# A change to a kernel

A Trainium2 kernel in raw Bass. Each change is traced through the code before it is run; then its result is given, and at the end why.

## The inputs

From the reference program:

~~~python
kernel_name = 'mk_decoder_preln_d1_seqx_r4_a7e439'
~~~

The reference program's inputs, by name, type and shape:

~~~text
x: float32 [4, 512, 512]
itok_BxS_13_99985: int32 [4, 512]
ctx_2048: float32 [4, 512, 512]
L0_attn_Wqk: float32 [512, 512]
L0_attn_bqk: float32 [512]
L0_attn_Wv: float32 [512, 512]
L0_attn_bv: float32 [512]
L0_attn_Wu: float32 [512, 512]
L0_attn_bu: float32 [512]
L0_attn_Wo: float32 [512, 512]
L0_attn_bo: float32 [512]
L0_attn_ln_g: float32 [512]
L0_attn_ln_b: float32 [512]
L0_ffn_W_up: float32 [2048, 512]
L0_ffn_W_gate: float32 [2048, 512]
L0_ffn_W_down: float32 [512, 2048]
~~~

## The kernel

This version passes the check below. Parts that the changes do not touch are left out, as marked.

~~~python
from contextlib import ExitStack
import numpy as np
import concourse.bass as bass
from concourse import mybir
ALU = mybir.AluOpType
ACT = mybir.ActivationFunctionType
AX = mybir.AxisListType
F32 = mybir.dt.float32
F16 = mybir.dt.float16
BF16 = mybir.dt.bfloat16
I32 = mybir.dt.int32
P = 128
B, S, D = 4, 512, 512
FF = 2048
K = D // P
T = S // P
NT = B * T
HD = 32
E = 4
VOCAB = 25000
STEPS = NT + E - 1
C = FF // P
CTX_SCALE = 256.0
HID_SCALE = 8.0
# ... lines 25 to 30 stand in the diff
        return es.enter_context(nc.sbuf_tensor(name, shape, dt))
    def sem(name):
        return es.enter_context(nc.semaphore(name))
    x_v = x.rearrange("b (t p) d -> p (b t) d", p=P)
    tok_v = itok.rearrange("b (t p) -> p (b t)", p=P)
# ... lines 36 to 42 left out
    xs_dram = nc.dram_tensor("sorted_tokens", (NT * P, D), F32, kind="Internal").ap()
    x1_dram = nc.dram_tensor("sorted_residual", (NT * P, D + 1), F32, kind="Internal").ap()
    xs_v = xs_dram.rearrange("(c p) d -> p c d", p=P)
    x1_v = x1_dram.rearrange("(c p) d -> p c d", p=P)
    rows = sb("rows", [P, NT, D + 1])
    w_att = sb("w_att", [P, 4, 2, K, D], F16)
    w_moe = sb("w_moe", [P, E, 2, K, D], F16)
    region = sb("region", [P, 6, T, D])
    stage = sb("stage", [P, 2, T, D])
    nrm = sb("nrm", [P, T, D])
    n2 = sb("n2", [P, T, D])
    tmp = sb("tmp", [P, 2, D])
    tmpA = sb("tmpA", [P, 2, D])
    late = sb("late", [P, 2, FF])
# ... lines 57 to 64 left out
    st = [sb(f"st{i}", [P, T, 6]) for i in range(3)]
    mv = [sb(f"mv{i}", [P, T, 2]) for i in range(3)]
# ... lines 67 to 70 left out
    qs = sb("qs", [P, 3])
    thr = sb("thr", [P, 2, 3])
    hk = sb("hk", [P, 2])
    tok = sb("tok", [P, NT], I32)
    tokf = sb("tokf", [P, NT])
    last = sb("last", [P, E])
# ... lines 77 to 81 left out
    starts_i = sb("starts_i", [P, STEPS], I32)
    own = sb("own", [P, STEPS])
    step_expert = sb("step_expert", [1, STEPS], I32)
    step_tile = sb("step_tile", [1, STEPS], I32)
    step_off = sb("step_off", [1, STEPS], I32)
    resid = rows[:, :, 0:D]
    row_id = rows[:, :, :].bitcast(I32)[:, :, D:D + 1]
    xT = late[:, 0].bitcast(F16).rearrange("p (i k s) -> p i k s", i=2, k=K)
    a32 = late[:, 1, 0:2 * D].rearrange("p (i d) -> p i d", i=2)
    kvm = late[:, 1, 2 * D:3 * D].rearrange("p (k e) -> p k e", k=K)
    head_mask = late[:, 1, 3 * D:4 * D].rearrange("p (k e) -> p k e", k=K)
    rt = region[:, 5, 0, 0:(3 * E + 1 + E) * NT].rearrange("p (e c) -> p e c", c=NT)
    ge, member, before = rt[:, 0:E + 1], rt[:, E + 1:2 * E + 1], rt[:, 2 * E + 1:3 * E + 1]
    scan = region[:, 5, 1, 0:2 * E * NT].rearrange("p (i e c) -> p i e c", i=2, e=E)
    qT, kk, vv, uT, on = [region[:, i] for i in range(5)]
    aT = region[:, 5].rearrange("p a b -> p (a b)").bitcast(F16).rearrange("p (h k s) -> p h k s", h=2, k=K)
    tern = [region[:, 2 * i:2 * i + 2].rearrange("p a b c -> p (a b c)").bitcast(BF16)
            .rearrange("p (c n) -> p c n", c=C) for i in range(3)]
    signs = late[:, :, :].bitcast(BF16).rearrange("p q (s r d) -> p q s r d", s=2, r=T)
# ... lines 101 to 120 stand in the diff
        ident_made pool_const started scatter_out starts_made bias_added rs1_first rs1 rs_o rs_o_last rs2 rs2_last rs3
        w_hi w_lo ctx_mm ctx_hi ctx_lo abs_done abs_mm scale_step
        route_step route_pos steps_made route_mm route_read route_ready
        x_stat x_aggr x_norm t1_mm x_hi x_lo
# ... lines 125 to 132 stand in the diff
            eng.lower_val(value)
        eng.wait_ge(s["started"], 1)
        eng.wait_ge(s[name], value)
    block = es.enter_context(nc.Block())
    @block.sync
    def _(sp):
        for t in range(T):
            sp.dma_start(resid[:, t], x_v[:, t]).then_inc(s[f"x_first{t}"], 16)
        sp.dma_start(att_slot[0], att_v[0]).then_inc(s["att_in0"], 16)
        for i, v in enumerate((bqk, bu, ln_g, ln_b)):
            sp.dma_start(cols[:, i], column(v), allow_slow_non_contiguous=True).then_inc(s["cols_in"], 16)
        sp.dma_start(tok[:, :], tok_v, allow_slow_non_contiguous=True).then_inc(s["tok_in"], 16)
        for m in (1, 2, 3):
            sp.dma_start(att_slot[m], att_v[m]).then_inc(s[f"att_in{m}"], 16)
        sp.dma_start(bv_bc[:, :], bv.partition_broadcast(P)).then_inc(s["rows_in"], 16)
        sp.dma_start(bo_bc[:, :], bo.partition_broadcast(P)).then_inc(s["rows_in"], 16)
        sp.dma_start(resid[:, T:NT], x_v[:, T:NT]).then_inc(s["x_rest"], 16)
        def expert_weights(b):
            sp.dma_start(stage[:, 0], ctx_v[:, bass.ds(b, 1)].rearrange("p a r d -> p (a r) d")).then_inc(
                s["stage_in0"], 16)
        def summed_unit(b, j, slot):
            sp.dma_start(stage[:, slot], unit_v[j][:, bass.ds(b, 1)].rearrange("p a r d -> p (a r) d")).then_inc(
                s[f"stage_in{slot}"], 16)
        def weights(b, first):
            if first:
                sp.wait_ge(s["w_lo"], 1)
                expert_weights(b)
                sp.wait_ge(s["w_lo"], 2)
                summed_unit(b, 0, 1)
            else:
                sp.wait_ge(s["abs_done"], 3 * b - 1)
                expert_weights(b)
                sp.wait_ge(s["abs_done"], 3 * b)
                summed_unit(b, 0, 1)
            sp.wait_ge(s["ctx_mm"], 4 * b + 4)
            summed_unit(b, 1, 0)
            sp.wait_ge(s["abs_done"], 3 * b + 1)
# ... lines 170 to 173 left out
        def unit(g, j):
            sp.dma_start(unit_slot[j], unit_v[j][:, bass.ds(g, 1)].rearrange("p a r d -> p (a r) d")).then_inc(
                s[f"unit_in{j}"], 16)
        def sorted_tile(i):
            sp.dma_start(xs_slot[i % 3], xs_v[:, i]).then_inc(s[f"xs_in{i % 3}"], 16)
        def sorted_residual(b):
            sp.dma_start(rows[:, T * b:T * b + T], x1_v[:, T * b:T * b + T]).then_inc(s[f"x1_in{b}"], 16)
        sp.wait_ge(s["abs_done"], 3 * B - 1)
        unit(0, 0)
        sp.wait_ge(s["abs_done"], 3 * B)
        unit(0, 1)
        sp.wait_ge(s["t1_mm"], T * B)
        unit(0, 2)
        sp.wait_ge(s["scattered"], 16 * NT)
        for i in range(3):
            sorted_tile(i)
        sp.wait_ge(s["sign_b"], 1)
        unit(1, 0)
        sp.wait_ge(s["x1_sent"], 16 * NT)
        sorted_residual(0)
        sp.wait_ge(s["sign_b"], 2)
        unit(1, 1)
        sp.wait_ge(s["sign_b"], 3)
        unit(1, 2)
        for n in range(6):
            sp.wait_ge(s["tx_mm"], n + 1)
            sorted_tile(n + 3)
            if n % 2 == 0:
                sorted_residual(1 + n // 2)
            sp.wait_ge(s["sign_b"], n + 4)
            unit(2 + n // 3, n % 3)
# ... lines 205 to 218 stand in the diff
    def _(pool):
        pool.memset(ones[:, :], 1.0).then_inc(s["pool_const"], 1)
        pool.memset(halfs[:, :], -0.5).then_inc(s["pool_const"], 1)
        pool.wait_ge(s["pool_const"], 2)
# ... lines 223 to 227 left out
        def late_constants():
# ... lines 229 to 237 left out
            pool.iota(starts_i[:, :], pattern=[[P, STEPS]], base=0, channel_multiplier=0).then_inc(s["starts_made"], 1)
            pool.iota(lane_i[:, :], pattern=[[0, 1]], base=0, channel_multiplier=1).then_inc(s["starts_made"], 1)
            pool.iota(row_id.rearrange("p n o -> p (n o)"), pattern=[[P, NT]], base=0, channel_multiplier=1).then_inc(s["starts_made"], 1)
        def rsqrt(i, aggr, wait, tiles, done, k):
            wait_apart(pool, aggr, wait)
            pool.tensor_scalar(ve[i][:, tiles], mv[i][:, tiles, 1], LN_EPS, 0.0, ALU.add, ALU.add).then_inc(s[done], 1)
            pool.wait_ge(s[done], 2 * k + 1)
            pool.tensor_tensor(rs[i][:, tiles], ve[i][:, tiles], halfs[:, tiles], ALU.pow).then_inc(s[done], 1)
# ... lines 246 to 249 left out
        def scatter(b, t):
            pool.wait_ge(s["x2_norm"], T * b + t + 1)
            pool.indirect_dma_start(xs_dram, row_of(T * b + t), n2[:, t], None).then_inc(s["scattered"], 16)
# ... lines 253 to 255 left out
        def batch(b):
            pool.wait_ge(s["x_norm"], T * b + T)
            pool.wait_ge(s["v_bias"], T * b + 1)
            for t in range(T):
                pool.tensor_tensor(resid[:, T * b + t], resid[:, T * b + t], bo_bc[:, :], ALU.add).then_inc(s["bias_added"], 1)
# ... lines 261 to 278 left out
        def step_tables():
# ... lines 280 to 282 left out
            part = [sv[:, i] for i in range(6, 9)]
# ... lines 284 to 300 left out
            count_of(t4, tile, [float(S * m) for m in range(1, B)])
            made_by(pool.tensor_scalar(t4, t4, float(2 * K * S - S), 0.0, ALU.mult, ALU.add))
            made_by(pool.tensor_tensor(t4, t4, tile, ALU.add))
            made_by(pool.tensor_scalar(row, tile, 1.0 / P, 0.0, ALU.mult, ALU.add))
# ... lines 305 to 316 left out
        rsqrt_tile(2, "x2_aggr", T * (B - 1), 0, "rs2_last")
        for t in range(1, T):
            rsqrt_tile(2, "x2_aggr", T * (B - 1), t, "rs2_last")
            scatter(B - 1, t - 1)
# ... lines 321 to 341 stand in the diff
        def first_norm(b1, tiles=range(T)):
            for t in tiles:
                act.wait_ge(s["t1_mm"], T * b1 + t + 1)
                act.activation(xT[:, 0, :, t * P:(t + 1) * P], tr[t % 2].rearrange("p (k s) -> p k s", k=K),
                               ACT.Copy).then_inc(s["x_hi"], 1)
        def split(m):
            act.wait_ge(s[f"att_in{m}"], 16)
            act.activation(w_att[:, m, 0], att_slot[m], ACT.Copy).then_inc(s["w_hi"], 1)
        def ctx_hi(b, k):
            act.wait_ge(s["ctx_mm"], 4 * b + k + 1)
            act.activation(w_moe[:, bass.ds(b, 1), 0, k].rearrange("p a d -> p (a d)"), prep[:, :], ACT.Copy,
                           scale=CTX_SCALE).then_inc(s["ctx_hi"], 1)
        def affine(b, k):
# ... lines 355 to 357 left out
            act.activation(tmpA[:, k % 2], tr[k % 2][:, :], ACT.Identity, bias=cols[:, 3, k:k + 1],
                           scale=cols[:, 2, k:k + 1]).then_inc(s["n_aff"], 1)
        def gated_hi(b, k):
            act.wait_ge(s["a_mul"], K * b + k + 1)
            act.activation(aT[:, 0, k], a32[:, k % 2], ACT.Copy).then_inc(s["a_hi"], 1)
        def v_act(b, t):
            act.wait_ge(s["v_bias"], T * b + t + 1)
            act.activation(vv[:, t], vv[:, t], ACT.Silu).then_inc(s["v_act"], 1)
        def magnitudes(b, j):
            slot, n = ((1, 1), (0, 2), (1, 2))[j]
            act.wait_ge(s[f"stage_in{slot}"], 32 * b + 16 * n)
            act.activation(stage[:, slot], stage[:, slot], ACT.Abs,
                           accum_out=absacc[:, j, bass.ds(b, 1)]).then_inc(s["abs_done"], 1)
        def batch(b, first, last):
            for m in range(K):
# ... lines 373 to 375 left out
                act.activation(tmp[:, m % 2], acc[m % 2][:, :], ACT.Exp, bias=cols[:, 0, m:m + 1]).then_inc(s["q_exp"], 1)
# ... lines 377 to 398 left out
            for t in range(T):
                act.wait_ge(s["tk_mm"], T * b + t + 1)
                act.activation(kk[:, t], tr[t % 2][:, :], ACT.Copy).then_inc(s["k_copy"], 1)
# ... lines 402 to 424 left out
        def u_act(b, m):
            act.wait_ge(s["u_mm"], K * b + m + 1)
            act.activation(uT[:, m], acc[m % 2][:, :], ACT.Silu, bias=cols[:, 1, m:m + 1]).then_inc(s["u_act"], 1)
        def o_copies(b):
            act.wait_ge(s["tn_mm"], K * b)
            for t in range(T):
                act.wait_ge(s["o_mm"], T * b + t + 1)
                act.activation(on[:, t], o_ps[t % 2][:, :], ACT.Copy).then_inc(s["o_copy"], 1)
        def unit_copies(g, j):
            for r in range(T):
                act.wait_ge(s["unit_mm"], T * (3 * g + j) + r + 1)
                if j < 2:
                    dst, src = tern[j][:, bass.ds(T * g + r, 1)].rearrange("p a n -> p (a n)"), q_ps[r][:, :]
                else:
                    dst, src = tern[j][:, T * r:T * r + T, bass.ds(P * g, P)], q_ps[r].rearrange("p (c d) -> p c d", c=T)
                act.activation(dst, src, ACT.Copy).then_inc(s["unit_copy"], 1)
# ... lines 441 to 466 left out
        gated_hi(B - 1, 3)
        unit_copies(0, 0)
        unit_copies(0, 1)
        def xs_hi(i):
# ... lines 471 to 480 stand in the diff
            act.activation(sil, z_ps[:, :], ACT.Silu, scale=1.0 / CTX_SCALE).then_inc(s["z_act"], 1)
            if i + 1 < NT:
                xs_hi(i + 1)
            if i == 0:
                unit_copies(0, 2)
            elif i < 10:
                unit_copies(1 + (i - 1) // 3, (i - 1) % 3)
# ... lines 488 to 523 stand in the diff
            dve.bn_stats(st[i][:, t], src).then_inc(s[stat], 1)
        def aggregate(i, t, stat, n, aggr):
            wait_apart(dve, stat, n)
            dve.bn_aggr(mv[i][:, t], st[i][:, t]).then_inc(s[aggr], 1)
        def normalise(i, dst, src, t, done):
            dve.tensor_scalar(dst, src, mv[i][:, t, 0:1], rs[i][:, t:t + 1], ALU.subtract, ALU.mult).then_inc(s[done], 1)
        def x_tile(n):
            return resid[:, bass.ds(n, 1)].rearrange("p a d -> p (a d)")
        def first_stats(b1):
            for t in range(T):
                tile_stats(0, t, x_tile(T * b1 + t), "x_stat")
            for t in range(T):
                aggregate(0, t, "x_stat", T * b1 + T, "x_aggr")
        def first_norm(b1):
            dve.wait_ge(s["rs1"], 2 * b1)
            dve.wait_ge(s["t1_mm"], T * b1)
            for t in range(T):
                normalise(0, nrm[:, t], x_tile(T * b1 + t), t, "x_norm")
        def first_norm_lo(b1, tiles):
            for t in tiles:
                dve.wait_ge(s["x_hi"], T * b1 + t + 1)
                cut = slice(t * P, (t + 1) * P)
                dve.tensor_tensor(xT[:, 1, :, cut], tr[t % 2].rearrange("p (k s) -> p k s", k=K),
                                  xT[:, 0, :, cut], ALU.subtract).then_inc(s["x_lo"], 1)
        def split(m):
            dve.wait_ge(s["w_hi"], m + 1)
            dve.tensor_tensor(w_att[:, m, 1], att_slot[m], w_att[:, m, 0], ALU.subtract).then_inc(s["w_lo"], 1)
# ... lines 551 to 565 left out
        def routing_starts():
            dve.wait_ge(s["route_mm"], 2)
            route(dve.tensor_copy(scan[:, 0], kv_ps[:, 0:E * NT].rearrange("p (e c) -> p e c", e=E)))
            dve.tensor_tensor(before[:, :, :], kv_ps[:, E * NT:2 * E * NT].rearrange("p (e c) -> p e c", e=E),
                              scan[:, 0], ALU.subtract).then_inc(s["route_read"], 1)
# ... lines 571 to 610 left out
        def gated_mul(b, k, last=False):
# ... lines 612 to 646 left out
        def ctx_lo(b, k):
            dve.wait_ge(s["ctx_hi"], 4 * b + k + 1)
            hi = w_moe[:, bass.ds(b, 1), 0, k].rearrange("p a d -> p (a d)")
            lo = w_moe[:, bass.ds(b, 1), 1, k].rearrange("p a d -> p (a d)")
# ... lines 651 to 739 left out
        def signs_of(g, j):
# ... lines 741 to 744 left out
            else:
                dve.wait_ge(s["u_mm" if q == 0 else "o_mm"], NT)
            dve.tensor_scalar(signs[:, q % 2, 0], unit_slot[j], thr[:, 0, j:j + 1], None, ALU.is_gt).then_inc(s["sign_a"], 1)
            dve.tensor_scalar(signs[:, q % 2, 1], unit_slot[j], thr[:, 1, j:j + 1], -1.0, ALU.is_lt,
                              ALU.mult).then_inc(s["sign_b"], 1)
# ... lines 750 to 761 left out
        dve.tensor_reduce(abssum[:, :], absacc[:, :, :], AX.X, ALU.add).then_inc(s["scale_step"], 1)
# ... lines 763 to 771 left out
        dve.tensor_scalar(qs[:, :], prep[:, 0:3], 1.0 / (FF * D), Q_EPS, ALU.mult, ALU.add).then_inc(s["scale_step"], 1)
        dve.wait_ge(s["scale_step"], 2)
        dve.tensor_scalar(thr[:, 0], qs[:, :], 0.5, None, ALU.mult).then_inc(s["scale_step"], 1)
        dve.tensor_scalar(thr[:, 1], qs[:, :], -0.5, None, ALU.mult).then_inc(s["scale_step"], 1)
        dve.tensor_tensor(hk[:, 1:2], qs[:, 0:1], qs[:, 1:2], ALU.mult).then_inc(s["scale_step"], 1)
        dve.wait_ge(s["scale_step"], 5)
        dve.tensor_scalar(hk[:, 1:2], hk[:, 1:2], qs[:, 2:3], HID_SCALE, ALU.mult, ALU.mult).then_inc(s["scale_step"], 1)
        dve.reciprocal(hk[:, 0:1], qs[:, 0:1]).then_inc(s["scale_step"], 1)
        dve.wait_ge(s["scale_step"], 7)
        dve.tensor_scalar(hk[:, 0:1], hk[:, 0:1], 1.0 / HID_SCALE, None, ALU.mult).then_inc(s["scale_step"], 1)
# ... lines 782 to 793 left out
        def xs_lo(i):
            dve.wait_ge(s["xs_hi"], i + 1)
            hi, lo = (x3T[:, i // T, h, :, (i % T) * P:(i % T + 1) * P] for h in range(2))
            dve.tensor_tensor(lo, tx_ps.rearrange("p (k s) -> p k s", k=K), hi, ALU.subtract).then_inc(s["xs_lo"], 1)
        def y_add(i):
            tile = dve.value_load(step_tile[0:1, i:i + 1], min_val=0, max_val=NT - 1)
            dve.wait_ge(s["y_mm"], i + 1)
            dve.wait_ge(s["y_evac"], i)
            if i < NT and i % T == 0:
# ... lines 803 to 819 stand in the diff
            elif i < 10:
                signs_of(1 + (i - 1) // 3, (i - 1) % 3)
            dve.wait_ge(s["z_act"], i + 1)
            dve.wait_ge(s["h_hi"], i)
# ... lines 824 to 887 stand in the diff
            for i in range(4):
                mm = pe.transpose(dst[:, i * P:(i + 1) * P], src(i), ident[:, :])
            return mm
        def partial(dst, lhs, rhs, pairs, chunks, start, stop):
            steps = [(i, j, k) for k in chunks for i, j in pairs]
            for n, step in enumerate(steps):
                mm = pe.matmul(dst, lhs(*step), rhs(*step), start=(start and n == 0), stop=(stop and n == len(steps) - 1))
            return mm
        ones_b = ones[:, :].bitcast(BF16)
        def keep_busy(bank, n):
            for i in range(n):
                pe.matmul(bank[:, 0:P], ones_b[:, 0:P], ones_b[:, P:2 * P], start=True, stop=True)
        def product(dst, lhs, rhs):
            return partial(dst, lhs, rhs, PARTS, range(K), True, True)
        def first_norm(b1, tiles):
            for t in tiles:
# ... lines 904 to 906 left out
                elif not (isinstance(b1, int) and b1 == 0):
                    pe.wait_ge(s["k_copy"], T * b1 - 1 + t)
                transposes(tr[t % 2], lambda k: nrm[:, t, k * P:(k + 1) * P]).then_inc(s["t1_mm"], 1)
        def ctx_part(b, k):
            pe.wait_ge(s["ctx_lo"], 4 * b + k)
            transposes(prep, lambda r: stage[:, 0, r, k * P:(k + 1) * P]).then_inc(s["ctx_mm"], 1)
# ... lines 913 to 923 left out
        def project(b, bank_free):
# ... lines 925 to 927 left out
            for t in range(T):
# ... lines 929 to 936 left out
                dst = acc[t % 2][:, :]
                lhs, rhs = lambda i, j, k: aT[:, i, k, cut], lambda i, j, k: w_att[:, 3, j, k]
                if bank_free is None and t == 0:
                    for k in range(K):
                        pe.wait_ge(s["a_lo"], K * b + k + 1)
                        mm = partial(dst, lhs, rhs, PARTS, [k], k == 0, k == K - 1)
                    mm.then_inc(s["wo_mm"], 1)
                else:
                    product(dst, lhs, rhs).then_inc(s["wo_mm"], 1)
# ... lines 946 to 955 left out
        def batch(b, first, last):
            if not first:
                pe.wait_ge(s["x_lo"], T * b + T)
            for m in range(K):
# ... lines 960 to 964 left out
                dst = acc[m % 2][:, :]
# ... lines 966 to 1029 left out
            for m in range(K):
                cut = slice(m * P, (m + 1) * P)
                for t in range(T):
                    mm = pe.matmul(kv_ps[:, cut], kk[:, t, cut], vv[:, t, cut], start=(t == 0), stop=(t == T - 1))
# ... lines 1034 to 1037 left out
            for t in range(T):
# ... lines 1039 to 1043 left out
                for k in range(K):
                    cut = slice(k * P, (k + 1) * P)
                    mm = pe.matmul(o_ps[t % 2][:, cut], qT[:, k, t * P:(t + 1) * P], kvm[:, k], start=True, stop=True)
# ... lines 1047 to 1054 left out
        def unit_transposes(g, j):
            u = 3 * g + j
            pe.wait_ge(s["sign_b"], u + 1)
            for r in range(T):
                if u > 0:
                    pe.wait_ge(s["unit_copy"], T * (u - 1) + r + 1)
                for q in range(T):
                    cut = slice(q * P, (q + 1) * P)
                    for h in range(2):
                        mm = pe.matmul(q_ps[r][:, cut], signs[:, u % 2, h, r, cut], ident_b[:, :],
                                         start=(h == 0), stop=(h == 1))
                mm.then_inc(s["unit_mm"], 1)
# ... lines 1067 to 1086 left out
        pe.wait_ge(s["o_copy"], NT)
# ... lines 1088 to 1097 left out
        def first(i):
            w = weights_of(i)
            off = pe.value_load(step_off[0:1, i:i + 1], min_val=0, max_val=(B - 1) * 2 * K * S + S - P)
            pe.wait_ge(s["xs_lo"], min(i, NT - 1) + 1)
            pe.wait_ge(s["h_mul"], i)
            product(z_ps[:, :], lambda i, j, k: sorted_T[:, bass.ds(off + (i * K + k) * S, P)], w).then_inc(s["z_mm"], 1)
        def second(i):
            w = weights_of(i)
            pe.wait_ge(s["h_lo"], i + 1)
            pe.wait_ge(s["y_evac"], i)
            product(y_ps[:, :], lambda i, j, k: hT[:, i, k * P:(k + 1) * P], w).then_inc(s["y_mm"], 1)
        def expert_step(i):
            first(i)
            if i + 1 < NT:
                xs_transpose(i + 1)
            if i > 0:
                second(i - 1)
            if i == 0:
                unit_transposes(0, 2)
            elif i < 10:
                unit_transposes(1 + (i - 1) // 3, (i - 1) % 3)
            pe.wait_ge(s["h_mul"], i + 1)
            pe.wait_ge(s["h_lo"], i)
            transposes(th_ps, lambda k: h32[:, k * P:(k + 1) * P]).then_inc(s["th_mm"], 1)
        pe.wait_ge(s["route_ready"], 3)
# ... lines 1123 to 1189 stand in the diff
        'L0_ffn_W_down']
def kernel(**inputs):
    import concourse.bacc as _bacc
    from concourse.bass_utils import run_bass_kernel_spmd as _run
    nc = _bacc.Bacc("TRN2", target_bir_lowering=False, num_devices=1)
# ... lines 1195 to 1199 left out
    args.append(nc.dram_tensor("out_0_dram", (B, S, D), F32, kind="ExternalOutput").ap())
# ... lines 1201 to 1203 left out
~~~

## The check

Each version is built for the chip and then run in the instruction-level simulator with its race detector on. The run must end, and the outputs must be finite and agree with the reference within bounds. A version can fail by a data race, a semaphore race, a deadlock, NaN or inf, wrong values, a read of memory that it has not written, or a refusal by the build. The simulator fills memory that was never written with NaN and refuses most reads of bytes that still belong to an earlier tile.

## Change 1, to the kernel above

~~~diff
--- before.py
+++ after.py
@@ -25,6 +25,7 @@
 LN_EPS = 1e-5
 Q_EPS = 1e-8
 PARTS = ((0, 0), (1, 0), (0, 1))
+READ = (2, 1, 2, 3, 5, 6, 7)
 def decoder(nc, x, itok, ctx_w, Wqk, bqk, Wv, bv, Wu, bu, Wo, bo, ln_g, ln_b, W_up, W_gate, W_down, out):
     es = ExitStack()
     def sb(name, shape, dt=F32):
@@ -101,20 +102,32 @@
     sorted_T = w_att[:].rearrange("p a b c d -> p (a b c d)")
     x3T = w_att
     att_slot = [stage[:, 0], stage[:, 1], on, n2[:, :, :]]
-    out_slot = [stage[:, 0, t] for t in range(T)]
+    out_slot = [w_moe[:, 0].rearrange("p a b c -> p (a b c)").bitcast(F32).rearrange("p (t d) -> p t d", t=T)[:, t] for t in range(T)]
     unit_slot = [stage[:, 0], stage[:, 1], nrm[:, :, :]]
     xs_slot = [n2[:, i] for i in range(3)]
     sv = w_moe[:, E - 1, 0, 0].bitcast(F32)[:, 0:9 * STEPS].rearrange("p (i j) -> p i j", j=STEPS)
     sil, h32 = tmp[:, 0], tmp[:, 1]
-    x3h = nrm[:, 1].bitcast(F16).rearrange("p (i d) -> p i d", i=2)
     tA = tmpA[:].rearrange("p a b -> p (a b)").bitcast(F16).rearrange("p (i h n) -> p i h n", i=2, h=2)
     hT = tA[:, 1]
-    hid = tA
-    hid_late = n2[:, 0:2].rearrange("p a d -> p (a d)").bitcast(F16).rearrange("p (i h n) -> p i h n", i=2, h=2)
+    H = S // 2
+    x3_flat = nrm[:].rearrange("p a d -> p (a d)")
+    x3_part = x3_flat.rearrange("p (n s) -> p n s", s=H)
+    x3h = stage[:, 1].rearrange("p a d -> p (a d)").bitcast(F16)[:, 0:2 * 7 * H].rearrange("p (h n) -> p h n", h=2)
+    x3S = [w_att[:, 2 * i:2 * i + 2].rearrange("p a b c d -> p (a b c d)")[:, 0:2 * 7 * 2 * H] for i in range(2)]
+    x3S_in = [v.rearrange("p (h c s) -> p h c s", h=2, s=H) for v in x3S]
+    x3S_part = [v.rearrange("p (h n k s) -> p h n k s", h=2, n=7, k=2) for v in x3S]
+    sums_late = late[:, :, :].bitcast(BF16).rearrange("p i (j c n) -> p i j c n", j=2, c=C // 2)
+    sums_stage = stage[:, 0].rearrange("p a d -> p (a d)").bitcast(BF16).rearrange("p (j c n) -> p j c n", j=2, c=C // 2)
+    top, bottom = slice(0, C // 2), slice(C // 2, C)
+    A11, A12, A21, A22 = [[tern[j][:, c, k] for j in range(2)] for c in (top, bottom) for k in (slice(0, D // 2), slice(D // 2, D))]
+    S1, S2, S3, S4 = [sums_late[:, 0, j] for j in range(2)], [sums_late[:, 1, j] for j in range(2)], A21, [sums_stage[:, j] for j in range(2)]
+    u11, u21, u12, u22 = [n2[:, i] for i in range(4)]
+    g11, g21, g12, g22 = tmp[:, 0], tmp[:, 1], tmpA[:, 0], tmpA[:, 1]
+    hid = w_moe[:, 1].rearrange("p a b c -> p (a b c)").rearrange("p (u h q s) -> p u h q s", u=4, h=2, q=2)
     ps = [es.enter_context(nc.psum_tensor(f"bank{i}", [P, 512], F32)) for i in range(8)]
     acc, tr, kv_ps, o_ps, prep = ps[0:2], ps[2:4], ps[4], ps[5:7], ps[7]
     z_ps, y_ps, tx_ps, th_ps, q_ps = ps[0], ps[1], ps[2], ps[3], ps[4:8]
-    ffy_ps, up_ps, gate_ps = ps[0:4], ps[4], ps[5]
+    ffy_ps, wk_ps = ps[0:4], ps[4:8]
     names = """x_first0 x_first1 x_first2 x_first3 x_rest cols_in rows_in tok_in att_in0 att_in1 att_in2
         att_in3 stage_in0 stage_in1 scattered x1_sent x1_in0 x1_in1 x1_in2 x1_in3 xs_in0 xs_in1 xs_in2 unit_in0 unit_in1 unit_in2
         out_done0 out_done1 out_done2 out_done3
@@ -125,8 +138,8 @@
         q_mm q_exp q_clip q_elu tn_mm n_aff a_mul a_hi a_lo v_mm v_bias v_act wo_mm x1_done
         x2_stat x2_aggr x2_norm tk_mm k_copy u_mm u_act kv_mm kv_evac o_mm o_copy o_stat o_aggr o_norm
         tx_mm xs_hi xs_lo z_mm z_act h_mul th_mm h_hi h_lo y_mm y_evac sign_a sign_b unit_mm unit_copy
-        x3_stat x3_aggr x3_norm x3_hi x3_lo x3_in
-        up_mm gate_mm up_act hid_mul hid_hi hid_lo down_mm down_last out_made""".split()
+        x3_stat x3_aggr x3_norm x3_sum x3_hi x3_lo x3_hi_in x3_lo_in up_sums gate_sums
+        up_mm up_add up_act gate_mm gate_add hid_mul hid_hi hid_lo down_mm out_made""".split()
     s = {n: sem(n) for n in names}
     def wait_apart(eng, name, value):
         if not isinstance(value, int):
@@ -205,14 +218,19 @@
         for i in range(9, NT):
             sp.wait_ge(s["tx_mm"], i - 2)
             sorted_tile(i)
-        def x3_turned(b):
-            for t in range(T):
-                sp.wait_ge(s["x3_lo"], T * b + t + 1)
-                sp.dma_start_transpose(
-                    out=x3T[:, b, :, :, t * P:(t + 1) * P].rearrange("p i k s -> p (i k) s"),
-                    in_=x3h.rearrange("p i d -> p (i d)")).then_inc(s["x3_in"], 16)
+        def x3_turned(b, p):
+            for h in range(2):
+                sp.wait_ge(s["x3_lo" if h else "x3_hi"], 2 * b + p + 1)
+                sp.dma_start_transpose(out=x3S_in[b % 2][:, h, :, p * P:(p + 1) * P], in_=x3h[:, h]).then_inc(
+                    s["x3_lo_in" if h else "x3_hi_in"], 16)
+        sp.wait_ge(s["z_mm"], 11)
         for b in range(B):
-            x3_turned(b)
+            if b == 1:
+                sp.wait_ge(s["z_mm"], STEPS)
+            elif b > 1:
+                sp.wait_ge(s["gate_mm"], 7 * T * (b - 1))
+            for p in range(2):
+                x3_turned(b, p)
         for t in range(T):
             sp.wait_ge(s[f"out_done{t}"], 16 * B)
     @block.gpsimd
@@ -321,21 +339,52 @@
         scatter(B - 1, T - 1)
         pool.memset(halfs[:, :], -0.5).then_inc(s["scatter_out"], 1)
         scatter_residual(B - 1)
-        def third_rsqrt(i):
-            rsqrt(0, "x3_aggr", i + 1, slice(0, 1), "rs3", i)
+        def third_rsqrt(k):
+            rsqrt(0, "x3_aggr", 2 * k + 2, slice(2 * (k % 2), 2 * (k % 2) + 2), "rs3", k)
+        def x3_lo(k):
+            pool.wait_ge(s["x3_hi"], k + 1)
+            if k > 0:
+                pool.wait_ge(s["x3_lo_in"], 16 * k)
+            pool.tensor_tensor(x3h[:, 1], x3_flat[:, 0:7 * H], x3h[:, 0], ALU.subtract).then_inc(s["x3_lo"], 1)
+        def gate_sum(dst, a, b, op, n):
+            if n > 0:
+                pool.wait_ge(s["gate_sums"], n)
+            pool.tensor_tensor(dst, a, b, op).then_inc(s["gate_sums"], 1)
         def send_out(b):
             for t in range(T):
                 pool.wait_ge(s["out_made"], T * b + t + 1)
                 pool.indirect_dma_start(out_rows, bass.IndirectOffsetOnAxis(ap=row_id[:, T * b + t], axis=0),
                                         out_slot[t], None).then_inc(s[f"out_done{t}"], 16)
-        for t in range(T):
-            third_rsqrt(t)
+        def hid_lo(n, q, u, g):
+            pool.wait_ge(s["hid_hi"], 4 * n + q + 1)
+            pool.tensor_tensor(hid[:, u, 1].rearrange("p q s -> p (q s)"), g, hid[:, u, 0].rearrange("p q s -> p (q s)"),
+                               ALU.subtract).then_inc(s["hid_lo"], 1)
+        third_rsqrt(0)
+        third_rsqrt(1)
+        pool.wait_ge(s["unit_copy"], 12 * T)
+        gate_sum(S1[1], A21[1], A22[1], ALU.add, 0)
+        x3_lo(0)
+        gate_sum(S3[1], A11[1], A21[1], ALU.subtract, 1)
+        gate_sum(S2[1], S1[1], A11[1], ALU.subtract, 2)
+        x3_lo(1)
+        gate_sum(S4[1], A12[1], S2[1], ALU.subtract, 3)
+        def group(b, t):
+            n = T * b + t
+            if n < NT - 1:
+                hid_lo(n, 0, 0, g11)
+                hid_lo(n, 1, 3, g22)
+            if b + 1 < B and t % 2 == 0:
+                third_rsqrt(2 * b + 2 + t // 2)
+            if b + 1 < B and t % 2 == 1:
+                x3_lo(2 * b + 2 + t // 2)
+            if n < NT - 1:
+                hid_lo(n, 2, 1, g21)
+                hid_lo(n, 3, 2, g12)
+            if t == 0 and b > 0:
+                send_out(b - 1)
         for b in range(B):
             for t in range(T):
-                if b + 1 < B:
-                    third_rsqrt(T * (b + 1) + t)
-                if t == 0 and b > 0:
-                    send_out(b - 1)
+                group(b, t)
         send_out(B - 1)
     @block.scalar
     def _(act):
@@ -471,10 +520,11 @@
             act.wait_ge(s["tx_mm"], i + 1)
             act.activation(x3T[:, i // T, 0, :, (i % T) * P:(i % T + 1) * P], tx_ps.rearrange("p (k s) -> p k s", k=K),
                            ACT.Copy).then_inc(s["xs_hi"], 1)
-        def x3_hi(i):
-            act.wait_ge(s["x3_norm"], i + 1)
-            act.wait_ge(s["x3_in"], 16 * i)
-            act.activation(x3h[:, 0], nrm[:, 0], ACT.Copy).then_inc(s["x3_hi"], 1)
+        def x3_hi(k):
+            act.wait_ge(s["x3_sum"], 4 * k + 4)
+            if k > 0:
+                act.wait_ge(s["x3_hi_in"], 16 * k)
+            act.activation(x3h[:, 0], x3_flat[:, 0:7 * H], ACT.Copy).then_inc(s["x3_hi"], 1)
         def expert_step(i):
             act.wait_ge(s["z_mm"], i + 1)
             act.wait_ge(s["h_mul"], i)
@@ -488,36 +538,37 @@
             act.wait_ge(s["th_mm"], i + 1)
             act.wait_ge(s["y_mm"], i)
             act.activation(hT[:, 0], th_ps[:, :], ACT.Copy).then_inc(s["h_hi"], 1)
-            if 14 <= i < 14 + T:
-                x3_hi(i - 14)
+            if i in (11, 14):
+                x3_hi((i - 11) // 3)
         xs_hi(0)
         for i in range(STEPS):
             expert_step(i)
-        def group(b, t, first, nxt, ends=False):
-            for cc in range(4):
-                cf = C * b + 4 * t + cc
-                act.wait_ge(s["up_mm"], cf + 1)
-                act.wait_ge(s["hid_mul"], cf)
-                act.activation(sil, up_ps[:, :], ACT.Silu, scale=qs[:, 0:1]).then_inc(s["up_act"], 1)
-                act.wait_ge(s["hid_mul"], cf + 1)
-                if not (first and cc < 2) and not (ends and cc >= 2):
-                    act.wait_ge(s["down_mm"], cf - 1)
-                if first and cc == 1:
-                    act.wait_ge(s["y_mm"], STEPS)
-                dst = hid_late if ends and cc >= 2 else hid
-                act.activation(dst[:, cc % 2, 0], h32, ACT.Copy).then_inc(s["hid_hi"], 1)
-                if nxt and cc == 2:
-                    x3_hi(T * (b + 1) + t)
-        def batch3(b, first, nxt):
-            group(b, 0, first, nxt)
-            with act.Fori(1, T if nxt else T - 1) as t:
-                group(b, t, False, nxt)
-            if not nxt:
-                group(b, T - 1, False, False, True)
-        batch3(0, True, True)
-        with act.Fori(1, B - 1) as b:
-            batch3(b, False, True)
-        batch3(B - 1, False, False)
+        def silu(n, q, dst, src):
+            act.activation(dst, src, ACT.Silu, scale=qs[:, 0:1]).then_inc(s["up_act"], 1)
+        def hid_hi(n, q, u, g):
+            act.wait_ge(s["hid_mul"], 4 * n + q + 1)
+            if n > 0:
+                act.wait_ge(s["down_mm"], 4 * n - 4 + (1, 3, 2, 4)[q])
+            act.activation(hid[:, u, 0].rearrange("p q s -> p (q s)"), g, ACT.Copy).then_inc(s["hid_hi"], 1)
+        def group(b, t):
+            n = T * b + t
+            act.wait_ge(s["up_add"], 7 * n + 2)
+            silu(n, 0, u11, u11)
+            act.wait_ge(s["up_add"], 7 * n + 5)
+            silu(n, 1, u22, u22)
+            act.wait_ge(s["up_add"], 7 * n + 6)
+            silu(n, 2, u21, u21)
+            act.wait_ge(s["up_add"], 7 * n + 7)
+            silu(n, 3, u12, u12)
+            hid_hi(n, 0, 0, g11)
+            if b + 1 < B and t % 2 == 1:
+                x3_hi(2 * b + 2 + t // 2)
+            hid_hi(n, 1, 3, g22)
+            hid_hi(n, 2, 1, g21)
+            hid_hi(n, 3, 2, g12)
+        for b in range(B):
+            for t in range(T):
+                group(b, t)
     @block.vector
     def _(dve):
         def tile_stats(i, t, src, stat):
@@ -803,17 +854,35 @@
                 dve.wait_ge(s[f"x1_in{i // T}"], 16)
             dve.scalar_tensor_tensor(out=x_tile(tile), in0=y_ps[:, :], scalar=own[:, i:i + 1], in1=x_tile(tile),
                                      op0=ALU.mult, op1=ALU.add).then_inc(s["y_evac"], 1)
-        def x3_stats(i):
-            dve.bn_stats(st[0][:, 0], x_tile(i)).then_inc(s["x3_stat"], 1)
-            wait_apart(dve, "x3_stat", i + 1)
-            dve.bn_aggr(mv[0][:, 0], st[0][:, 0]).then_inc(s["x3_aggr"], 1)
-        def x3_normalise(i):
-            dve.wait_ge(s["rs3"], 2 * i + 2)
-            dve.wait_ge(s["x3_lo"], i)
-            normalise(0, nrm[:, 0], x_tile(i), 0, "x3_norm")
-        def x3_lo(i):
-            dve.wait_ge(s["x3_hi"], i + 1)
-            dve.tensor_tensor(x3h[:, 1], nrm[:, 0], x3h[:, 0], ALU.subtract).then_inc(s["x3_lo"], 1)
+        def x3_stats(k):
+            b, p = k // 2, k % 2
+            for i in range(2):
+                tile_stats(0, 2 * p + i, x_tile(T * b + p + 2 * i), "x3_stat")
+            for i in range(2):
+                aggregate(0, 2 * p + i, "x3_stat", 2 * k + 2, "x3_aggr")
+        def x3_normalise(k):
+            b, p = k // 2, k % 2
+            dve.wait_ge(s["rs3"], 2 * k + 2)
+            if k > 0:
+                dve.wait_ge(s["x3_lo"], k)
+            left, right = x_tile(T * b + p), x_tile(T * b + p + 2)
+            normalise(0, nrm[:, 0], left, 2 * p, "x3_norm")
+            normalise(0, x3_part[:, 7], right[:, 0:H], 2 * p + 1, "x3_norm")
+            normalise(0, x3_part[:, 2], right[:, H:S], 2 * p + 1, "x3_norm")
+        def x3_sums(k):
+            def less(dst, a, b):
+                dve.tensor_tensor(x3_part[:, dst], x3_part[:, a], x3_part[:, b], ALU.subtract).then_inc(s["x3_sum"], 1)
+            dve.wait_ge(s["x3_norm"], 3 * k + 3)
+            less(3, 7, 0)
+            less(4, 2, 7)
+            dve.wait_ge(s["x3_sum"], 4 * k + 1)
+            less(5, 2, 3)
+            dve.wait_ge(s["x3_sum"], 4 * k + 3)
+            less(6, 1, 5)
+        def up_sum(dst, a, b, op, n):
+            if n > 0:
+                dve.wait_ge(s["up_sums"], n)
+            dve.tensor_tensor(dst, a, b, op).then_inc(s["up_sums"], 1)
         def expert_step(i):
             if i == 0:
                 signs_of(0, 2)
@@ -824,64 +893,106 @@
             dve.tensor_tensor(h32, z_ps[:, :], sil, ALU.mult).then_inc(s["h_mul"], 1)
             if i + 1 < NT:
                 xs_lo(i + 1)
-            if 15 <= i:
-                x3_lo(i - 15)
             if i > 0:
                 y_add(i - 1)
-            if 14 <= i < 14 + T:
-                x3_normalise(i - 14)
+            if i in (10, 13):
+                x3_normalise((i - 10) // 3)
+            if i in (11, 14):
+                x3_sums((i - 11) // 3)
             dve.wait_ge(s["h_hi"], i + 1)
             dve.tensor_tensor(hT[:, 1], th_ps[:, :], hT[:, 0], ALU.subtract).then_inc(s["h_lo"], 1)
-            if 13 <= i < 13 + T:
-                if i == 13:
-                    dve.wait_ge(s["y_evac"], i)
-                x3_stats(i - 13)
+            if i in (8, 9):
+                dve.wait_ge(s["y_evac"], i)
+                x3_stats(i - 8)
+            if i == 10:
+                dve.wait_ge(s["unit_copy"], 12 * T)
+                up_sum(S1[0], A21[0], A22[0], ALU.add, 0)
+            if i == 12:
+                up_sum(S3[0], A11[0], A21[0], ALU.subtract, 1)
+            if i == 15:
+                up_sum(S2[0], S1[0], A11[0], ALU.subtract, 2)
+            if i == 16:
+                up_sum(S4[0], A12[0], S2[0], ALU.subtract, 3)
         xs_lo(0)
         for i in range(STEPS):
             expert_step(i)
         y_add(STEPS - 1)
-        def finish(b, last):
-            if not last:
-                dve.wait_ge(s["down_mm"], C * b + C)
-            for t in range(T):
-                if last:
-                    dve.wait_ge(s["down_last"], t + 1)
+        def finish(b, tiles, parts):
+            for t, part in zip(tiles, parts):
+                dve.wait_ge(s["down_mm"], part)
+                if b > 0:
+                    dve.wait_ge(s[f"out_done{t}"], 16 * b)
                 dve.scalar_tensor_tensor(out=out_slot[t], in0=ffy_ps[t][:, :], scalar=hk[:, 1:2],
                                          in1=x_tile(T * b + t), op0=ALU.mult, op1=ALU.add).then_inc(s["out_made"], 1)
-        def group(b, t, begins, first, nxt, ends=False):
-            for cc in range(4):
-                cf = C * b + 4 * t + cc
-                if begins and cc == 1 and not first:
-                    finish(b - 1, False)
-                if nxt and cc == 0:
-                    x3_stats(T * (b + 1) + t)
-                if nxt and cc == 1:
-                    x3_normalise(T * (b + 1) + t)
-                dve.wait_ge(s["up_act"], cf + 1)
-                dve.wait_ge(s["gate_mm"], cf + 1)
-                dve.wait_ge(s["hid_hi"], cf)
-                dve.wait_ge(s["hid_lo"], cf)
-                dve.scalar_tensor_tensor(out=h32, in0=sil, scalar=hk[:, 0:1], in1=gate_ps[:, :], op0=ALU.mult,
-                                         op1=ALU.mult).then_inc(s["hid_mul"], 1)
-                dve.wait_ge(s["hid_hi"], cf + 1)
-                dst = hid_late if ends and cc >= 2 else hid
-                dve.tensor_tensor(dst[:, cc % 2, 1], h32, dst[:, cc % 2, 0], ALU.subtract).then_inc(s["hid_lo"], 1)
-                if nxt and cc == 2:
-                    x3_lo(T * (b + 1) + t)
-        def batch3(b, first, nxt):
-            group(b, 0, True, first, nxt)
-            with dve.Fori(1, T if nxt else T - 1) as t:
-                group(b, t, False, False, nxt)
-            if not nxt:
-                group(b, T - 1, False, False, False, True)
-            if not first:
-                for t in range(T):
-                    dve.wait_ge(s[f"out_done{t}"], 16 * b)
-        batch3(0, True, True)
-        with dve.Fori(1, B - 1) as b:
-            batch3(b, False, True)
-        batch3(B - 1, False, False)
-        finish(B - 1, True)
+        def gated(n, q, u, g):
+            dve.wait_ge(s["up_act"], 4 * n + q + 1)
+            dve.scalar_tensor_tensor(out=g, in0=u, scalar=hk[:, 0:1], in1=g, op0=ALU.mult, op1=ALU.mult).then_inc(
+                s["hid_mul"], 1)
+        def hid_lo(n, q, u, g):
+            dve.wait_ge(s["hid_hi"], 4 * n + q + 1)
+            dve.tensor_tensor(hid[:, u, 1].rearrange("p q s -> p (q s)"), g, hid[:, u, 0].rearrange("p q s -> p (q s)"),
+                              ALU.subtract).then_inc(s["hid_lo"], 1)
+        def group(b, t):
+            n = T * b + t
+            ends = n == NT - 1
+            nxt = 2 * b + 2 + t // 2 if b + 1 < B else None
+            def up_of(out, m, other):
+                dve.wait_ge(s["up_mm"], 7 * n + m + 1)
+                dve.tensor_tensor(out, wk_ps[(14 * n + m) % 4][:, :], other, ALU.add).then_inc(s["up_add"], 1)
+            def gate_of(out, m, other):
+                dve.wait_ge(s["gate_mm"], 7 * n + m + 1)
+                dve.tensor_tensor(out, wk_ps[(14 * n + 7 + m) % 4][:, :], other, ALU.add).then_inc(s["gate_add"], 1)
+            up_of(u12, 1, wk_ps[14 * n % 4][:, :])
+            up_of(u11, 2, wk_ps[14 * n % 4][:, :])
+            dve.wait_ge(s["up_add"], 7 * n + 1)
+            up_of(u21, 3, u12)
+            if t == 1 and b > 0:
+                finish(b - 1, (2, 3), (16 * b + 4, 16 * b + 4))
+            if nxt is not None and t % 2 == 1:
+                x3_normalise(nxt)
+            up_of(u12, 4, u12)
+            dve.wait_ge(s["up_add"], 7 * n + 3)
+            up_of(u22, 4, u21)
+            up_of(u21, 5, u21)
+            dve.wait_ge(s["up_add"], 7 * n + 4)
+            up_of(u12, 6, u12)
+            if nxt is not None and t % 2 == 0:
+                x3_stats(nxt)
+            if nxt is not None and t % 2 == 1:
+                x3_sums(nxt)
+            if n > 0:
+                dve.wait_ge(s["hid_lo"], 4 * n)
+            gate_of(g12, 1, wk_ps[(14 * n + 7) % 4][:, :])
+            gate_of(g11, 2, wk_ps[(14 * n + 7) % 4][:, :])
+            dve.wait_ge(s["gate_add"], 7 * n + 1)
+            gate_of(g21, 3, g12)
+            dve.wait_ge(s["gate_add"], 7 * n + 2)
+            gated(n, 0, u11, g11)
+            if t == 0 and b > 0:
+                finish(b - 1, (0, 1), (16 * b + 2, 16 * b + 2))
+            gate_of(g12, 4, g12)
+            dve.wait_ge(s["gate_add"], 7 * n + 3)
+            gate_of(g22, 4, g21)
+            if ends:
+                hid_lo(n, 0, 0, g11)
+            gate_of(g21, 5, g21)
+            dve.wait_ge(s["gate_add"], 7 * n + 5)
+            gated(n, 1, u22, g22)
+            dve.wait_ge(s["gate_add"], 7 * n + 4)
+            gate_of(g12, 6, g12)
+            dve.wait_ge(s["gate_add"], 7 * n + 6)
+            gated(n, 2, u21, g21)
+            if ends:
+                hid_lo(n, 1, 3, g22)
+            dve.wait_ge(s["gate_add"], 7 * n + 7)
+            gated(n, 3, u12, g12)
+            if ends:
+                hid_lo(n, 2, 1, g21)
+                hid_lo(n, 3, 2, g12)
+        for b in range(B):
+            for t in range(T):
+                group(b, t)
+        finish(B - 1, range(T), [4 * NT - 3 + i for i in range(T)])
     @block.tensor
     def _(pe):
         def transposes(dst, src):
@@ -1123,67 +1234,81 @@
         xs_transpose(0)
         for i in range(STEPS):
             expert_step(i)
-        def two_pass(dst, w, cf_c, b):
-            for i in range(2):
-                for k in range(K):
-                    mm = pe.matmul(dst, w[:, bass.ds(cf_c, 1), k * P:(k + 1) * P].rearrange("p a n -> p (a n)"),
-                                     x3T[:, bass.ds(b, 1), i, k].rearrange("p a s -> p (a s)"),
-                                     start=(i == 0 and k == 0), stop=(i == 1 and k == K - 1))
+        def part(bank, w, c, slot, m):
+            for q in range(2):
+                for h in range(2):
+                    for k in range(2):
+                        mm = pe.matmul(wk_ps[bank][:, q * H:(q + 1) * H], w[:, c + q, k * P:(k + 1) * P],
+                                       x3S_part[slot][:, h, m, k], start=(h == 0 and k == 0), stop=(h == 1 and k == 1))
             return mm
-        def down(cf, c, parity, start, stop):
-            pe.wait_ge(s["hid_lo"], cf + 1)
-            for t in range(T):
-                for i in range(2):
-                    mm = pe.matmul(ffy_ps[t][:, :], hid[:, parity, i, t * P:(t + 1) * P],
-                                     tern[2][:, bass.ds(c, 1)].rearrange("p a n -> p (a n)"),
-                                     start=(start and i == 0), stop=(stop and i == 1))
+        def down(c, u, tiles, begins, ends):
+            for t in tiles:
+                for q in range(2):
+                    for h in range(2):
+                        mm = pe.matmul(ffy_ps[t][:, :], hid[:, u, h, q, (t % 2) * P:(t % 2 + 1) * P], tern[2][:, c + q],
+                                       start=(begins and q == 0 and h == 0), stop=(ends and q == 1 and h == 1))
+            return mm
+        def downs(n, i):
+            t, b = n % T, n // T
+            u, c, tiles, lo = ((0, 2 * t, (0, 1), 1), (1, C // 2 + 2 * t, (0, 1), 3),
+                               (3, C // 2 + 2 * t, (2, 3), 2), (2, 2 * t, (2, 3), 4))[i]
+            pe.wait_ge(s["hid_lo"], 4 * n + lo)
+            if t == 0 and i % 2 == 0:
+                if b > 0:
+                    pe.wait_ge(s["out_made"], T * (b - 1) + i + 2)
+                else:
+                    pe.wait_ge(s["y_evac"], STEPS)
+            down(c, u, tiles, t == 0 and i % 2 == 0, t == T - 1 and i % 2 == 1).then_inc(s["down_mm"], 1)
+        def group(b, t):
+            n, slot, c = T * b + t, b % 2, 2 * t
+            def up(m, w, x):
+                if m >= 4:
+                    pe.wait_ge(s["up_add"], 7 * n + READ[m - 4])
+                elif n > 0:
+                    pe.wait_ge(s["gate_add"], 7 * n - 7 + READ[m + 3])
+                part((14 * n + m) % 4, w[0], c, slot, x).then_inc(s["up_mm"], 1)
+            def gate(m, w, x):
+                if m >= 4:
+                    pe.wait_ge(s["gate_add"], 7 * n + READ[m - 4])
+                else:
+                    pe.wait_ge(s["up_add"], 7 * n + READ[m + 3])
+                part((14 * n + 7 + m) % 4, w[1], c, slot, x).then_inc(s["gate_mm"], 1)
+            def downs_before(i):
+                if n > 0:
+                    downs(n - 1, i)
+            up(0, A11, 0)
+            up(1, S2, 5)
+            up(2, A12, 1)
+            up(3, S3, 4)
+            downs_before(0)
+            if n == 0:
+                second(STEPS - 1)
+            up(4, S1, 3)
+            up(5, A22, 6)
+            up(6, S4, 2)
+            downs_before(1)
+            gate(0, A11, 0)
+            gate(1, S2, 5)
+            gate(2, A12, 1)
+            gate(3, S3, 4)
+            downs_before(2)
+            gate(4, S1, 3)
+            gate(5, A22, 6)
+            gate(6, S4, 2)
+            downs_before(3)
+        pe.wait_ge(s["up_sums"], 4)
+        pe.wait_ge(s["gate_sums"], 4)
+        for b in range(B):
+            pe.wait_ge(s["x3_hi_in"], 32 * b + 32)
+            pe.wait_ge(s["x3_lo_in"], 32 * b + 32)
+            for t in range(T):
+                group(b, t)
+        c = C // 2 - 2
+        for t, (first, then) in enumerate((((0, 1), (1, 3)), ((0, 1), (1, 3)), ((3, 3), (2, 4)), ((3, 3), (2, 4)))):
+            for u, lo in (first, then):
+                pe.wait_ge(s["hid_lo"], 4 * NT - 4 + lo)
+                mm = down(c + C // 2 if u in (1, 3) else c, u, (t,), False, u == then[0])
             mm.then_inc(s["down_mm"], 1)
-        def group(b, t, begins, first, nxt, ends=False):
-            for cc in range(4):
-                c = 4 * t + cc
-                cf = C * b + c
-                begin = first and cc == 0
-                if not begin:
-                    pe.wait_ge(s["up_act"], cf)
-                two_pass(up_ps[:, :], tern[0], c, b).then_inc(s["up_mm"], 1)
-                if begin:
-                    second(STEPS - 1)
-                if not begin:
-                    pe.wait_ge(s["hid_mul"], cf)
-                two_pass(gate_ps[:, :], tern[1], c, b).then_inc(s["gate_mm"], 1)
-                if begins and cc == 0:
-                    if not first:
-                        down(cf - 1, C - 1, 1, False, True)
-                elif not (ends and cc > 0):
-                    if begins and cc == 1:
-                        if first:
-                            pe.wait_ge(s["y_evac"], STEPS)
-                        else:
-                            pe.wait_ge(s["out_made"], T * b)
-                    down(cf - 1, c - 1, (cc - 1) % 2, begins and cc == 1, False)
-        pe.wait_ge(s["unit_copy"], 12 * T)
-        pe.wait_ge(s["x3_in"], 16 * T)
-        def batch3(b, first, nxt):
-            if not first:
-                pe.wait_ge(s["x3_in"], 16 * T * b + 16 * T)
-            group(b, 0, True, first, nxt)
-            with pe.Fori(1, T if nxt else T - 1) as t:
-                group(b, t, False, False, nxt)
-            if not nxt:
-                group(b, T - 1, False, False, False, True)
-        batch3(0, True, True)
-        with pe.Fori(1, B - 1) as b:
-            batch3(b, False, True)
-        batch3(B - 1, False, False)
-        for t in range(T):
-            for cc in range(4):
-                src = hid if cc < 2 else hid_late
-                for i in range(2):
-                    if t == 0:
-                        pe.wait_ge(s["hid_lo" if i else "hid_hi"], C * B - 3 + cc)
-                    mm = pe.matmul(ffy_ps[t][:, :], src[:, cc % 2, i, t * P:(t + 1) * P], tern[2][:, C - 4 + cc],
-                                   start=False, stop=(cc == 3 and i == 1))
-            mm.then_inc(s["down_last"], 1)
     es.close()
 _INS = ['x', 'itok_BxS_13_99985', 'ctx_2048', 'L0_attn_Wqk', 'L0_attn_bqk', 'L0_attn_Wv', 'L0_attn_bv', 'L0_attn_Wu',
         'L0_attn_bu', 'L0_attn_Wo', 'L0_attn_bo', 'L0_attn_ln_g', 'L0_attn_ln_b', 'L0_ffn_W_up', 'L0_ffn_W_gate',
~~~

### Trace

1. The diff, hunk by hunk.
 - Constants: adds `READ = (2, 1, 2, 3, 5, 6, 7)`.
 - Views: `out_slot` moves to `w_moe[:, 0]`, `hid` to `w_moe[:, 1]`, `x3h` to `stage[:, 1]`. New views are `x3S` in `w_att`, sums in `late`, `stage[:, 0]` and in place in A21, `u..` in `n2`, and `g..` in `tmp`/`tmpA`. `wk_ps` is banks 4 to 7, `ffy_ps` banks 0 to 3.
 - Semaphores: adds `x3_sum`, `x3_hi_in`, `x3_lo_in`, `up_sums`, `gate_sums`, `up_add`, `gate_add`; drops `x3_in`, `down_last`.
 - Sync: two transposes per pair of tiles. Pool: rsqrt per pair, `x3_lo`, gate sums, `hid_lo`, `send_out`.
 - Scalar: `x3_hi`, four silus, four `hid_hi` per group.
 - Vector: stats, norms, sums, fourteen adds per group, `gated`, `finish`.
 - Tensor: seven products per matrix, `downs`, a new tail.

2. Algebra. With `left` in parts 0 and 1, B11 is part 0 and B21 is part 1; `right` gives B12 in part 7 and B22 in part 2. `less(3, 7, 0)` is B12-B11, `less(4, 2, 7)` is B22-B12, `less(5, 2, 3)` is B22-part 3, `less(6, 1, 5)` is B21-part 5. With S1=A21+A22, S2=S1-A11, S3=A11-A21, S4=A12-S2, the seven products are Winograd's, the sign of part 6 turning the usual subtraction into an add. The values agree.

3. Shapes. `x3h` holds 2*7*256 = 3584 of 4096 halves. `x3S` takes 7168 of the 8192 elements of two `w_att` slots. Fourteen 128-column blocks per transpose match c=14. `hid` is 4*2*2*256 = 4096, exactly `w_moe[:, 1]`. `out_slot` is 2048 fp32 in 4096 halves. All fit.

4. Does the first transpose overwrite sorted tiles still needed? Slot 0 holds tiles 0 to 7. `sp.wait_ge(s["z_mm"], 11)` means steps 0 to 10 are finished. With E-1 = 3 extra steps, step 11 reads tile 8 or later, provided the steps walk tiles in order; the lines making `step_tile` are left out. Slot 1 waits for `STEPS`. No fault follows from the printed lines.

5. `late` and `stage` reuse: `dve.wait_ge(s["unit_copy"], 12 * T)` and the Pool's same wait follow every unit transpose, so the signs have been read. S3 over A21 waits for sum 1, which read A21. S2 waits for 2, S4 for 3. Ordered.

6. PSUM reuse, group 0. `up(4)` takes product 0's bank and waits for `up_add` 2; product 0 is read by adds 1 and 2. `up(5)` waits for 1 and `up(6)` for 2. `gate(0)` takes product 3's bank and waits for 3; `gate(1)` waits for 5, since product 4 is read by adds 4 and 5. `gate(2)` and `gate(3)` wait for 6 and 7. The gate side has the same order, so `READ` is right.

7. Operands: `up_of(u12, 1, wk_ps[14 * n % 4][:, :])` gives a VectorE `tensor_tensor` two PSUM inputs; three more calls per group do the same (`u11`, `g12`, `g11`). The Trainium skill's PSUM page allows VectorE one PSUM tensor input and says the second is read as zeros with no error on the chip. Whether the builder refuses this, or the simulator models the zeros, no printed line shows. It stays open as a possible refusal or wrong value.

8. `u` and `g` hazards: adds that read an earlier result wait for its count (`7 * n + 1`, `+ 3`, `+ 4`). Silus wait for 2, 5, 6, 7, the final writes of u11, u22, u21, u12. Before gate writes, `dve.wait_ge(s["hid_lo"], 4 * n)` covers the last readers of `g`. Closed.

9. `down_mm` counting. `downs(n, i)` increments once per call, four per group, and runs inside PE group n+1 through `downs_before`. Thus PE group 1 brings the count to 4, group 2 to 8, group 3 to 12, group 4 to 16. Group 15 gives 60 and the tail 61 to 64, agreeing with `4 * NT - 3 + i`. Batch 0's tiles 0 and 1 are complete at 14 (n=3, i=1), and tiles 2 and 3 at 16.

10. What does `finish` wait for? At b=1, t=0 (n=4), Vector runs `finish(b - 1, (0, 1), (16 * b + 2, 16 * b + 2))`, so it waits for `down_mm` 18. Count 18 needs `downs(4, 0)` and `downs(4, 1)`, which PE issues in group 5.

11. Can PE get there? When Vector enters this wait it has issued gate adds 1 to 3 of group 4 and `gated(4, 0)`, so `gate_add` is 28+3 = 31. PE finishes group 4: `gate(4)` to `gate(6)` need at most 30, and `downs(3, 2)` and `downs(3, 3)` need `hid_lo` 14 and 16, which Vector already waited for. The count is then 16. In group 5, `up(0)` waits for 28+READ[3] = 31 and passes. `up(1)` waits for 28+READ[4] = 33. Gate adds 4 and 5 of group 4 come after `finish` in Vector's program, so 33 never arrives. PE stops at `up(1)`, ahead of `downs_before(0)` in group 5.

12. Could another increment lift `down_mm` from 16 to 18? The only other one is the PE tail, after all groups. Even with PE past `up(1)`, `downs(4, 0)` waits for `out_made` T*(b-1)+i+2 = 2, which only the blocked `finish` supplies. The cycle is closed twice over.

13. Other engines: Scalar and Pool wait in group 4 or 5 for `hid_mul` 18 or later from Vector; neither increments `down_mm` or `gate_add`. Nothing breaks the cycle. The t=1 call asks for 20 where 16 completes the tiles, the same excess of four, but is never reached.

14. Weighing: the wait of step 10 is unsatisfiable on every schedule, before any output row is sent. The two-PSUM operand could cause a build refusal first, but nothing printed establishes that; wrong values cannot be compared in a run that never ends. The forecast is a hang, with Vector at `down_mm` 18 and PE at `gate_add` 33.

Verdict before the run: it deadlocks (chance of passing: 3 in 100).

### Result

The version was refused by the build.

~~~text
AssertionError: tensor_tensor: in0 and in1 cannot both be in PSUM; an instruction reads at most one non-scalar input from PSUM (copy one to SBUF first)
  line 572, in decoder: @block.vector
  line 994, in _: group(b, t)
  line 945, in group: up_of(u12, 1, wk_ps[14 * n % 4][:, :])
  line 941, in up_of: dve.tensor_tensor(out, wk_ps[(14 * n + m) % 4][:, :], other, ALU.add).then_inc(s["up_add"], 1)
~~~

## Trying a fix

Step 7 found it, left open: `up_of(u12, 1, ...)`, line 945, passes in0 and in1 from PSUM; `u11`, `g12`, `g11` repeat it. Product 0 needs an SBUF copy. Step 10's hang lies behind: parts must be `16 * b - 2` and `16 * b`, per step 9.

~~~diff
--- before.py
+++ after.py
@@ -140,5 +140,5 @@
         tx_mm xs_hi xs_lo z_mm z_act h_mul th_mm h_hi h_lo y_mm y_evac sign_a sign_b unit_mm unit_copy
         x3_stat x3_aggr x3_norm x3_sum x3_hi x3_lo x3_hi_in x3_lo_in up_sums gate_sums
-        up_mm up_add up_act gate_mm gate_add hid_mul hid_hi hid_lo down_mm out_made""".split()
+        up_mm up_add up_act gate_mm gate_add hid_mul hid_hi hid_lo down_mm out_made first_copy""".split()
     s = {n: sem(n) for n in names}
     def wait_apart(eng, name, value):
@@ -943,10 +943,15 @@
                 dve.wait_ge(s["gate_mm"], 7 * n + m + 1)
                 dve.tensor_tensor(out, wk_ps[(14 * n + 7 + m) % 4][:, :], other, ALU.add).then_inc(s["gate_add"], 1)
-            up_of(u12, 1, wk_ps[14 * n % 4][:, :])
-            up_of(u11, 2, wk_ps[14 * n % 4][:, :])
+            def first_product(dst, made, bank, copies):
+                dve.wait_ge(s[made], 7 * n + 1)
+                dve.tensor_copy(dst, wk_ps[bank][:, :]).then_inc(s["first_copy"], 1)
+                dve.wait_ge(s["first_copy"], copies)
+            first_product(u11, "up_mm", 14 * n % 4, 2 * n + 1)
+            up_of(u12, 1, u11)
+            up_of(u11, 2, u11)
             dve.wait_ge(s["up_add"], 7 * n + 1)
             up_of(u21, 3, u12)
             if t == 1 and b > 0:
-                finish(b - 1, (2, 3), (16 * b + 4, 16 * b + 4))
+                finish(b - 1, (2, 3), (16 * b, 16 * b))
             if nxt is not None and t % 2 == 1:
                 x3_normalise(nxt)
@@ -963,6 +968,7 @@
             if n > 0:
                 dve.wait_ge(s["hid_lo"], 4 * n)
-            gate_of(g12, 1, wk_ps[(14 * n + 7) % 4][:, :])
-            gate_of(g11, 2, wk_ps[(14 * n + 7) % 4][:, :])
+            first_product(g11, "gate_mm", (14 * n + 7) % 4, 2 * n + 2)
+            gate_of(g12, 1, g11)
+            gate_of(g11, 2, g11)
             dve.wait_ge(s["gate_add"], 7 * n + 1)
             gate_of(g21, 3, g12)
@@ -970,5 +976,5 @@
             gated(n, 0, u11, g11)
             if t == 0 and b > 0:
-                finish(b - 1, (0, 1), (16 * b + 2, 16 * b + 2))
+                finish(b - 1, (0, 1), (16 * b - 2, 16 * b - 2))
             gate_of(g12, 4, g12)
             dve.wait_ge(s["gate_add"], 7 * n + 3)
~~~

Every add now has one PSUM input. The copies have their own count, 2 per group, so `up_add`, `gate_add` and `READ` stay valid; `u11` and `g11` are free when copied into. `finish` waits for 14 and 16 at b=1, which PE reaches without the blocked adds, and `out_made` then frees the downs. The risk is one more semaphore and a further fault in left-out lines, such as the order of `step_tile`. Chance of passing: 77 in 100.

The patched version passed the check.

The run confirms that the build now accepts the adds and that the waits can be met, in the simulator only, as the patched version was not run on a chip. The patch cures both faults. The first adds read what the copy has just written, and program order on Vector alone does not make that read safe, so they wait for `first_copy`. The two halves, copies and counts, were not run apart. The forecast's doubt about `step_tile` was a guess at left-out lines.

## Why change 1 failed

The rule decides the case by itself, whatever the semaphores do. The Trainium skill's PSUM page allows a VectorE instruction at most one tensor input from PSUM, and the build enforces it before any program exists. Before the change, `gate_ps` was the only PSUM input of its multiply, with `sil` in SBUF.

The second fault has its own rule. A wait may ask only for a count that its producer can reach without the waiter's later instructions. Before the change, `finish` waited for `C * b + C`, the count at which all of batch b's `down` calls were done. The new calls asked for a count that includes work of the next batch, and that work needed the output of the waiting `finish`.

The trace in hindsight. Step 7 found the very call but left it open: "Whether the builder refuses this, or the simulator models the zeros, no printed line shows." It had just stated that VectorE may take one PSUM tensor input, and the check lists "a refusal by the build", which comes before any run. `wk_ps` is set to `ps[4:8]`, which makes both operands PSUM for certain. Step 14 then ranked a run-time hang above a fault met earlier.

The second fault, steps 9 to 12, recounts correctly from the code. No version was run with that fault alone, so no run showed the hang. The patched version does not have it, since it asks for `16 * b - 2` and `16 * b`.

Step 4 says that `z_mm` 11 means steps 0 to 10 are finished. It means only that their first products are done, since `second(10)` comes later; as `second` does not read the sorted tiles, its conclusion is unharmed.

Step 13 is loose: Scalar would stop at the second `hid_hi` of group 4 for `hid_mul` 18, but Pool waits for `hid_hi` 18, not `hid_mul`. Step 8 closed the buffers with a wait that covers only `g`. It did not ask about rewriting `u12` after `gated(n, 3, u12, g12)`, which no wait in change 1 covers: both being Vector instructions in program order is all it has. In the patched version the wait for `first_copy` stands between the two and covers that read, and it passed.

To carry over. When a change gives a VectorE instruction two tensor inputs, resolve both to their memory; two PSUM tensor inputs break the skill page's limit of one. Here the build refused the `tensor_tensor`, before any wait could matter.
